# A change to a kernel

A Trainium2 kernel in raw Bass. Each change is traced through the code before it is run; then its result is given, and at the end why.

## The inputs

From the reference program:

~~~python
kernel_name = 'mk_adaln_d1_jaxref_r4_69b49a'
~~~

The reference program's inputs, by name, type and shape:

~~~text
L0_attn_out: float32 [4, 2048, 256]
L0_attn_Ww: float32 [256, 256]
L0_attn_Wr: float32 [256, 256]
L0_attn_decay: float32 [4]
L0_attn_log_alpha: float32 [4]
L0_ffn_w1_w: float32 [1024, 256]
L0_ffn_w1_s: float32 [1024]
L0_ffn_w2_w: float32 [1024, 256]
L0_ffn_w2_s: float32 [1024]
L0_ffn_h1_w: float32 [1024, 1024]
L0_ffn_h1_s: float32 [1024]
L0_ffn_h2_w: float32 [1024, 1024]
L0_ffn_h2_s: float32 [1024]
L0_ffn_w3_w: float32 [256, 1024]
L0_ffn_w3_s: float32 [256]
L0_c: float32 [4, 256]
L0_wmod: float32 [256, 1536]
~~~

## The kernel

This version passes the check below. Parts that the changes do not touch are left out, as marked.

~~~python
from contextlib import ExitStack
import numpy as np
import concourse.bass as bass
from concourse import mybir
F32 = mybir.dt.float32
F32R = mybir.dt.float32r
I32 = mybir.dt.int32
ACT = mybir.ActivationFunctionType
ALU = mybir.AluOpType
AX = mybir.AxisListType
P = 128
B, T, D = 4, 2048, 256
H, DH, C = 4, 64, 64
HID = 1024
KT = D // P
HK = HID // P
NB = B // 2
NP = NB * (H // 2)
STEPS = T // C
TOK = NB * P
HB = C // 2
SB = 8
FS = SB - 1
MASKS = 3
EPS = 1e-5
BLK_W1, BLK_W2 = 0, HK * KT
BLK_H1 = BLK_W2 + HK * KT
BLK_H2 = BLK_H1 + HK * HK
BLK_W3 = BLK_H2 + HK * HK
BLOCKS = BLK_W3 + HK * KT
SLOT = 8
SLOTS = BLOCKS // SLOT
STAGES = 4
EARLY = 2 * STAGES
CO_ID, CO_EYE = 0, P
CO_SUB = CO_EYE + SB
CO_MASK = CO_SUB + HB // SB
CO_UP = CO_MASK + MASKS * C
CO_DIST = CO_UP + C
CO_TURN = CO_DIST + 1
CO_ROW = CO_TURN + P
CO_BLK = CO_ROW + P
CO_E = CO_BLK + 2
CO_N = CO_E + 1
# ... lines 45 to 62 left out
def selectors():
    return np.repeat(np.eye(B, dtype=np.float32), C, axis=1)
def half(k):
    return slice(C * k, C * k + C)
def adaln_block(nc, x, wts, wv, wr, wmod, cT, scales, s3, decay, const, sel, out):
    pow_dram = nc.dram_tensor("decay_powers", (H, P), F32, kind="Internal").ap()
    with ExitStack() as ctx:
        def sb(name, shape, dt=F32, c=ctx):
            return c.enter_context(nc.sbuf_tensor(name, [P] + list(shape), dt))
        def sem(name):
            return ctx.enter_context(nc.semaphore(name))
        def sems(name, n):
            return [sem(f"{name}{i}") for i in range(n)]
        duo = [ctx.enter_context(nc.psum_tensor(f"duo{i}", [P, 2, 512], F32)) for i in range(2)]
        solo = [ctx.enter_context(nc.psum_tensor(f"solo{i}", [P, 512], F32)) for i in range(2)]
        mlp = [ctx.enter_context(nc.psum_tensor(f"mlp{i}", [P, 512], F32)) for i in range(2)]
# ... lines 79 to 94 left out
        state = sb("state", [NP, 2, DH])
# ... lines 96 to 114 left out
        def load_slot(sp, u):
            if u >= STAGES:
                sp.wait_ge(diff_done, u - STAGES + 1)
            sp.dma_start(wst[u % STAGES][:], wts[u]).then_inc(wst_in[u % STAGES], 16)
        def high_part(act, u):
            act.wait_ge(wst_in[u % STAGES], 16 * (u // STAGES + 1))
            act.copy(w_hi[:, SLOT * u:SLOT * (u + 1), :], wst[u % STAGES][:].rearrange("p (b n) -> p b n", n=P)).then_inc(hi_done, 1)
        def differs(dve, u):
            dve.wait_ge(hi_done, u + 1)
            if u > 0:
                dve.wait_ge(diff_done, u)
            dve.scalar_tensor_tensor(diff[:], wst[u % STAGES][:], 1.0,
                                     w_hi[:, SLOT * u:SLOT * (u + 1), :].bitcast(F32).rearrange("p b n -> p (b n)"),
                                     ALU.mult, ALU.not_equal, accum_out=slot_diff[:, u:u + 1]).then_inc(diff_done, 1)
        with ExitStack() as tmp:
# ... lines 130 to 137 left out
            NPAIR = H // 2
# ... lines 139 to 144 left out
            DEC_PAIR, DEC_ALL, DEC_ALPHA = slice(0, NPAIR), slice(NPAIR, NPAIR + H), slice(NPAIR + H, NPAIR + H + NPAIR)
            with nc.Block() as block:
# ... lines 147 to 182 left out
                def _(pool):
                    pool.wait_ge(decay_in, 16)
                    pool.wait_ge(const_in, 16)
                    pool.tensor_scalar(edec[:, 0:NPAIR + H], dec[:, 0:NPAIR + H], -1.0, None, ALU.mult).then_inc(pool_done, 1)
                    pool.tensor_copy(edec[:, DEC_ALPHA], dec[:, DEC_ALPHA]).then_inc(pool_done, 1)
                    pool.memset(chunk_decay[:], float(C)).then_inc(pool_done, 1)
# ... lines 189 to 198 left out
                def _(dve):
                    dve.wait_ge(exp_ready, 1)
                    dve.tensor_scalar(gam[:, 0:NPAIR + H], gam[:, 0:NPAIR + H], 1.0, None, ALU.add).then_inc(gamma_mid, 1)
                    dve.wait_ge(gamma_mid, 1)
                    dve.reciprocal(gam[:, 0:NPAIR + H], gam[:, 0:NPAIR + H]).then_inc(gamma_ready, 1)
# ... lines 204 to 219 left out
                    def modulation():
# ... lines 221 to 231 left out
                        dve.tensor_scalar(sgn[0:B], sgn[0:B], -1.0, None, ALU.add)
                        dve.tensor_scalar(mag[0:B], mag[0:B], 0.25, None, ALU.max).then_inc(gate_done, 1)
                        dve.wait_ge(gate_done, 2)
                        dve.tensor_tensor(g, mag[0:B], sgn[0:B], ALU.mult).then_inc(gate_done, 1)
# ... lines 236 to 281 left out
def main(nc, ctx, sb, sem, sems, env):
    (x, wts, out, duo, solo, mlp, w_hi, wv_sb, wr_sb, con, scale_sb, ca1, sa, ga, gbs, cb1, sbm, level_mask, intra_mask,
     head_decay, tail_decay, chunk_decay, minus_half, flag_i, state, rT, xin, last, act_hi, act_lo, slot_diff, any_diff, row_diff) = (env[k] for k in (
        "x", "wts", "out", "duo", "solo", "mlp", "w_hi", "wv_sb", "wr_sb", "con", "scale_sb", "ca1", "sa", "ga", "gbs", "cb1", "sbm",
        "level_mask", "intra_mask", "head_decay", "tail_decay", "chunk_decay", "minus_half", "flag_i", "state", "rT",
        "xin", "last", "act_hi", "act_lo", "slot_diff", "any_diff", "row_diff"))
# ... lines 288 to 304 left out
    gram = sb("gram", [2, NP, C])
    intra = sb("intra", [2, NP, C])
# ... lines 307 to 315 left out
    mi = sb("mi", [2 * NP, HB])
# ... lines 317 to 339 left out
    ss_floor, rinv_ready, r_ready, gah_ready, base_ready = (sem(k) for k in (
        "ss_floor", "rinv_ready", "r_ready", "gah_ready", "base_ready"))
    hT_full, hT_ready, rT_full, rT_carry, rT_ready = (sem(k) for k in ("hT_full", "hT_ready", "rT_full", "rT_carry", "rT_ready"))
    v_full, v_ready, kg_ready = sem("v_full"), sem("v_ready"), sem("kg_ready")
    keys_in, last_in = sem("keys_in"), sem("last_in")
    gram_full, intra_ready, rg_ready = sem("gram_full"), sem("intra_ready"), sem("rg_ready")
    gram_ready, silu_loaded = sems("gram_ready", 2), sem("silu_loaded")
    near_ready, cross_ready, far_ready = sem("near_ready"), sem("cross_ready"), sem("far_ready")
    low_ready, sub_ready, row_ready, term_ready = sem("low_ready"), sems("sub_ready", FS), sems("row_ready", FS), sems("term_ready", FS)
# ... lines 349 to 355 left out
    state_decayed = sem("state_decayed")
    o_state_ready, oT_ready, ao_full, ao_scaled, x1_ready = sem("o_state_ready"), sem("oT_ready"), sem("ao_full"), sem("ao_scaled"), sem("x1_ready")
    ln2_stats, ln2_mv, ln2_ve, ln2_rstd, xn2_ready = (sem(k) for k in (
        "ln2_stats", "ln2_mv", "ln2_ve", "ln2_rstd", "xn2_ready"))
    h2T_full, h2_ready, xh_ready, xl_ready = sem("h2T_full"), sem("h2_ready"), sem("xh_ready"), sem("xl_ready")
    l_full, l_act, l_ready = sems("l_full", 3), sems("l_act", 3), sems("l_ready", 3)
    prod_ready, l1_hi = sem("prod_ready"), sem("l1_hi")
    y_full, y_mid, y_ready = sems("y_full", NB), sems("y_mid", NB), sem("y_ready")
    y_out = sem("y_out")
    w_in = sem("w_in")
    y_half = sems("y_half", NB)
    layers = [(name, m) for name in ("l1", "l2", "l3") for m in range(HK)]
    mixed = [("start", 0), ("y", 0), ("ln2", 0), ("y", 1), ("values", 0), ("gram", 0), ("pred", 0)]
    between = [("intra", 0), ("fs", 0), ("fs", 1), ("fs", 2), ("fs", 3), ("expand", 0), ("n", 1), ("n", 2), None, ("n", 3), ("keys", 0), ("mi", 0), None,
               ("upd", 0), None, ("new", 0), None, ("state", 0), None, ("attn_out", 0), None, None, ("norm2", 0)]
    for k, item in enumerate(layers):
        mixed += [item] + [x for x in between[k:k + 1] if x]
    mixed += [("silu", 0)]
    next_norm = {("n", 1): "stats", ("n", 2): "norm", ("n", 3): "length", ("upd", 0): "unit"}
    slot_at = {layers[(len(layers) - 4) * i // (SLOTS - EARLY)]: EARLY + i for i in range(SLOTS - EARLY)}
    def walk(part, now_on, pre=None, split=None):
        has_att, has_mlp, has_y, has_next = now_on
        for name, k in mixed:
            if name == "y":
                if has_y:
                    part(name, k)
            elif name in ("l1", "l2", "l3", "ln2"):
                if has_mlp:
                    part(name, k)
                elif has_att and split and (name, k) in slot_at:
                    split(slot_at[name, k])
            elif has_att:
                part(name, k)
            if has_next and pre and (name, k) in next_norm:
                pre(next_norm[name, k])
    ALL = (True, True, True, True)
    def first_step(step):
        step(0, 0, (True, False, False, True))
    def run(eng, step):
        step(1, 1, (True, True, False, True))
        step(2, 0, ALL)
        with nc.Fori(2, STEPS // 2, engines=(eng.engine,), hint_back_edge=True) as i:
            step(2 * i - 1, 1, ALL)
            step(2 * i, 0, ALL)
        step(STEPS - 1, 1, (True, True, True, False))
        step(STEPS, 0, (False, True, True, False))
        step(STEPS + 1, 1, (False, False, True, False))
    def after(eng, semaphore, value):
        if not isinstance(value, int) or value > 0:
            eng.wait_ge(semaphore, value)
    def tokens(dram, c, t):
        rows = slice(t * C, (t + 1) * C) if isinstance(t, int) else bass.ds(t * C, C)
        return dram[c::2, rows, :].rearrange("b p d -> p b d")
    def grams(e):
        return duo[1][:, e, 0:NP * (C + 1)].rearrange("p (q n) -> p q n", n=C + 1)
    def nth(n, k):
        return HK * n - (HK - 1 - k)
    blocks = [(q, c, e) for q in range(NP) for c, e in ((0, 0), (1, 1), (0, 1), (1, 0))]
    quarters = [(e, q, c, i) for e in range(2) for q in range(NP) for c in range(2) for i in range(2)]
    def quarter(c, i):
        return slice(C * c + HB * i, C * c + HB * i + HB)
    def of_head(ap):
        return ap.rearrange("p (k n) -> p k n", n=HB)
    pair_of = [(b, hp) for b in range(NB) for hp in range(H // 2)]
    UNITS = 3 * HK + 2 * NB
    unit = {key: u for u, key in enumerate(layers)} | {("y", b): 3 * HK + 2 * b for b in range(NB)}
    def units_done(m, u):
        return UNITS * m - (UNITS - 1 - u)
    with nc.Block() as block:
        @block.sync
        def _(sp):
            def load(parts):
                for dst, blk, count in parts:
                    sp.dma_start(w_full[:, dst:dst + count, :],
                                 wts[blk // SLOT].rearrange("p (b n) -> p b n", n=P)[:, blk % SLOT:blk % SLOT + count, :]).then_inc(w_in, 32 // len(parts))
            def load_layers(m):
                for k in range(HK):
                    if k == 0:
                        after(sp, y_full[NB - 1], m - 1)
                    else:
                        sp.wait_ge(l_full[0], nth(m, k - 1))
                    load([(KT * i, w + KT * k, KT) for i, w in enumerate((BLK_W1, BLK_W2))])
                for i, w in ((1, BLK_H1), (2, BLK_H2)):
                    for k in range(HK):
                        if k == 0:
                            sp.wait_ge(l_full[i - 1], nth(m, HK - 1))
                        else:
                            sp.wait_ge(l_full[i], nth(m, k - 1))
                        load([(0, w + HK * k, HK)])
            def load_last(m):
                for k in range(NB):
                    if k == 0:
                        sp.wait_ge(l_full[2], nth(m, HK - 1))
                    else:
                        sp.wait_ge(y_full[k - 1], m)
                    load([(0, BLK_W3, SLOT)])
                    sp.wait_ge(y_half[k], m)
                    load([(0, BLK_W3 + SLOT, SLOT)])
            def program(general):
                run(sp, lambda *args: step(general, *args))
            kg_rows = kg[:].rearrange("p (b q) e d -> p b (q e d)", b=NB)
            def keys():
                for c in range(2):
                    sp.dma_start(kg_rows[C * c + 1:C * c + C], r[C * c:C * c + C - 1]).then_inc(keys_in, 16)
                    sp.dma_start(kg_rows[C * c:C * c + 1], last[C * c:C * c + 1]).then_inc(keys_in, 16)
            def last_token(n):
                sp.wait_ge(keys_in, 64 * (n + 1))
                for c in range(2):
                    sp.dma_start(last[C * c:C * c + 1], r[C * c + C - 1:C * c + C]).then_inc(last_in, 16)
            def load_tokens(t):
                for c in range(2):
                    sp.dma_start(xin[half(c)], tokens(x, c, t)).then_inc(x_in, 16)
            def step(general, n, g, now_on):
                has_att, has_mlp, has_y, has_next = now_on
                if has_att:
                    sp.wait_ge(base_ready, n + 1)
                    keys()
                if has_next:
                    load_tokens(n + 1)
                if has_att:
                    last_token(n)
                if has_y:
                    if general:
                        load_last(n - 1)
                    sp.wait_ge(y_ready, n - 1)
                    for c in range(2):
                        sp.dma_start(tokens(out, c, n - 2), y[half(c)]).then_inc(y_out, 16)
                if has_mlp and general:
                    load_layers(n)
            sp.wait_ge(r_ready, 1)
            keys()
            sp.wait_ge(base_ready, 1)
            load_tokens(1)
            last_token(0)
            for u in range(EARLY + STAGES, SLOTS):
                load_slot(sp, u)
            sp.wait_ge(flag_set, 1)
# ... lines 493 to 499 left out
        def _(pool):
            def rsqrt(dst, src, done):
                pool.tensor_tensor(dst[:], src[:], minus_half[:, 0:src.shape[1]], ALU.pow).then_inc(done, 1)
            def pre(name, nxt):
                if name == "stats":
                    pool.wait_ge(ln1_ve, nxt)
                    rsqrt(rstd1, ve1, ln1_rstd)
                if name == "length":
                    pool.wait_ge(ss_floor, nxt)
                    rsqrt(rinv, ssm, rinv_ready)
            def residual(nxt, now):
                pool.wait_ge(h_ready, nxt)
                pool.tensor_tensor(gah[:], h[:], ga, ALU.mult).then_inc(gah_ready, 1)
                pool.wait_ge(gah_ready, nxt)
                if now is not None:
                    pool.wait_ge(x1_ready, now)
                pool.tensor_tensor(base[:], xin[:], gah[:], ALU.add).then_inc(base_ready, 1)
            def masked(slot, mask, e):
                return pool.tensor_tensor(lv[slot][:, e].rearrange("p (b q) n -> p b (q n)", b=NB),
                                          gram[:, e].rearrange("p (b q) n -> p b (q n)", b=NB),
                                          level_mask[:, mask, e].rearrange("p q n -> p (q n)").unsqueeze(1).to_broadcast([P, NB, P]), ALU.mult)
            def step(n, g, now_on):
                now, has_next = n + 1, now_on[3]
                def part(name, k):
                    if name == "start":
                        pool.wait_ge(rT_ready, now)
                        pool.tensor_tensor(rg[:].rearrange("p (b q) c n -> p b (q c) n", b=NB),
                                           rT[:].rearrange("p (b q) c n -> p b (q c) n", b=NB)[:, :, :, 1:C + 1],
                                           head_decay[:].rearrange("p q c n -> p (q c) n").unsqueeze(1).to_broadcast([P, NB, H, C]),
                                           ALU.mult).then_inc(rg_ready, 1)
                    if name == "gram":
                        for e in range(2):
                            pool.wait_ge(gram_ready[e], now)
                            ins = masked(0, 0, e)
                        ins.then_inc(near_ready, 1)
                        for e in range(2):
                            ins = masked(1, 1, e)
                        ins.then_inc(cross_ready, 1)
                    if name == "n" and k == 1:
                        pool.wait_ge(low_ready, now)
                        for e in range(2):
                            ins = masked(0, 2, e)
                        ins.then_inc(far_ready, 1)
                    if name == "pred":
                        pool.wait_ge(inter_full, now)
                        by_head = state[:].rearrange("p (b q) c d -> p b q (c d)", b=NB)
                        pool.tensor_tensor(by_head, by_head, chunk_decay[:].unsqueeze(1).unsqueeze(3).to_broadcast([P, NB, H // 2, 2 * DH]),
                                           ALU.mult).then_inc(state_decayed, 1)
                    if name == "attn_out":
                        pool.wait_ge(ln2_ve, now)
                        rsqrt(rstd2, ve2, ln2_rstd)
                        if has_next:
                            residual(n + 2, now)
                walk(part, now_on, lambda name: pre(name, n + 2))
# ... lines 554 to 559 left out
        def _(act):
            def step(n, g, now_on):
                now = n + 1
                def part(name, k):
# ... lines 564 to 569 left out
                    if name == "gram":
                        act.wait_ge(gram_full, now)
                        for e in range(2):
                            act.copy(gram[:, e], grams(e)[:, :, 0:C]).then_inc(gram_ready[e], 1)
                    if name == "pred":
                        act.wait_ge(inter_full, now)
                        act.copy(o_state[:].rearrange("p q n -> p (q n)"), solo[1][:]).then_inc(o_state_ready, 1)
                    if name == "n" and k == 1:
                        act.wait_ge(step_full, now)
# ... lines 579 to 582 left out
                    if name == "mi":
                        act.wait_ge(mi_full, now)
                        act.copy(mi[:].rearrange("p k n -> p (k n)"), duo[0][:, 0, 0:2 * NP * HB]).then_inc(mi_ready, 1)
                    if name == "upd":
                        act.wait_ge(inv_t_ready[1], now)
                        for i in range(2):
# ... lines 589 to 596 left out
                        ins.then_inc(invT_ready, 1)
                    if name == "new":
                        act.wait_ge(vn_full, now)
                        act.copy(vn[:].rearrange("p q e n -> p (q e n)"), solo[1][:]).then_inc(vn_ready, 1)
                    if name == "ln2":
                        act.wait_ge(h2T_full, n)
                        for kt in range(KT):
                            for b in range(B):
                                cols = slice(kt * TOK + b * C, kt * TOK + b * C + C)
                                ins = act.activation(h2[:].rearrange("p k b n -> p (k b n)")[:, cols], solo[1][:, cols], ACT.Identity,
                                                     bias=sbm[:, kt, b:b + 1], scale=cb1[:, kt, b:b + 1])
                        ins.then_inc(h2_ready, 1)
                    if name == "silu":
                        after(act, silu_loaded, n)
                        act.activation(unused[:], con[:, CO_E:CO_E + 1], ACT.Silu).then_inc(silu_loaded, 1)
                    if name == "l1":
                        act.wait_ge(l_full[0], nth(n, k))
                        if k >= 2:
                            act.wait_ge(prod_ready, nth(n, k - 2))
                        act.activation(gate[k % 2][:], mlp[k % 2][:, 0:TOK], ACT.Silu,
                                       scale=scale_sb[:, 0, k:k + 1]).then_inc(l_act[0], 1)
                        for j in ([k - 1] if k > 0 else []) + ([k] if k == HK - 1 else []):
                            act.wait_ge(prod_ready, nth(n, j))
                            act.copy(act_hi[0][:, j, :], full[j % 2][:]).then_inc(l1_hi, 1)
                    if name in ("l2", "l3"):
                        layer = 1 if name == "l2" else 2
                        act.wait_ge(l_full[layer], nth(n, k))
                        if k >= 2:
                            act.wait_ge(l_ready[layer], nth(n, k - 2))
                        else:
                            act.wait_ge(l_ready[layer - 1], nth(n, HK - 2 + k))
                        s = scale_sb[:, layer + 1, k:k + 1]
                        act.activation(full[k % 2][:], mlp[k % 2][:, 0:TOK], ACT.Gelu, scale=s)
                        act.activation(act_hi[layer % 2][:, k, :], mlp[k % 2][:, 0:TOK], ACT.Gelu, scale=s).then_inc(l_act[layer], 1)
                walk(part, now_on, split=lambda slot: high_part(act, slot))
            first_step(step)
            run(act, step)
        @block.vector
        def _(dve):
            def norm_stats(src, st, mv, ve, count, stats_done, mv_done, ve_done):
                for b in range(NB):
                    ins = dve.bn_stats(st[:, b, :], src[:, b, :])
                ins.then_inc(stats_done, 1)
                dve.wait_ge(const_in, 16)
                dve.wait_ge(stats_done, count)
                for b in range(NB):
                    ins = dve.bn_aggr(mv[:, b, :], st[:, b, :])
                ins.then_inc(mv_done, 1)
                dve.wait_ge(mv_done, count)
                dve.tensor_scalar(ve[:], mv[:, :, 1], EPS, None, ALU.add).then_inc(ve_done, 1)
            def pre(name, nxt):
                if name == "stats":
                    dve.wait_ge(x_in, 32 * nxt)
                    norm_stats(xin, st1, mv1, ve1, nxt, ln1_stats, ln1_mv, ln1_ve)
                if name == "norm":
                    dve.wait_ge(ln1_rstd, nxt)
                    after(dve, base_ready, nxt - 1)
                    for b in range(NB):
                        ins = dve.scalar_tensor_tensor(h[:, b, :], xin[:, b, :], mv1[:, b, 0:1], ca1[:, b, :], ALU.subtract, ALU.mult)
                    ins.then_inc(h_mid, 1)
                    dve.wait_ge(h_mid, nxt)
                    for b in range(NB):
                        ins = dve.scalar_tensor_tensor(h[:, b, :], h[:, b, :], rstd1[:, b:b + 1], sa[:, b, :], ALU.mult, ALU.add)
                    ins.then_inc(h_ready, 1)
                    dve.wait_ge(h_ready, nxt)
                    after(dve, last_in, 32 * (nxt - 1))
                    dve.tensor_tensor(r[:], h[:], h[:], ALU.mult).then_inc(sq_ready, 1)
                    dve.wait_ge(sq_ready, nxt)
                    dve.tensor_reduce(ss[:], r[:].rearrange("p b (h d) -> p (b h) d", h=H), AX.X, ALU.add).then_inc(ss_ready, 1)
                    dve.wait_ge(ss_ready, nxt)
                    dve.tensor_scalar(ssm[:], ss[:], 1e-24, None, ALU.max).then_inc(ss_floor, 1)
                if name == "unit":
                    dve.wait_ge(rinv_ready, nxt)
                    dve.tensor_tensor(r[:].rearrange("p b (h d) -> p (b h) d", h=H), h[:].rearrange("p b (h d) -> p (b h) d", h=H),
                                      rinv[:].unsqueeze(2).to_broadcast([P, NB * H, DH]), ALU.mult).then_inc(r_ready, 1)
            def step(n, g, now_on):
                now = n + 1
                def low_part(layer, k):
                    dve.tensor_tensor(act_lo[layer % 2][:, k, :], full[k % 2][:], act_hi[layer % 2][:, k, :].bitcast(F32),
                                      ALU.subtract).then_inc(l_ready[layer], 1)
                def part(name, k):
                    if name == "start":
# ... lines 679 to 682 left out
                        dve.tensor_copy(rT_cols[:, :, 1:C + 1], duo[0][:, 1, :].rearrange("p (q n) -> p q n", n=C)).then_inc(rT_ready, 1)
                    if name == "keys":
                        dve.wait_ge(keys_in, 64 * now)
                        by_head = kg[:].rearrange("p (b q) e d -> p b (q e) d", b=NB)
# ... lines 687 to 727 left out
                    if name == "n" and k == 3:
# ... lines 729 to 731 left out
                        dve.transpose(inv_t[:].rearrange("p k n -> p (k n)"), inv[:].rearrange("p k n -> p (k n)")).then_inc(inv_t_ready[1], 1)
                    if name == "state":
                        by_chunk = "p q (c n) -> p c q n"
                        dve.wait_ge(ds_full, now)
                        dve.wait_ge(o_state_ready, now)
                        dve.tensor_tensor(oT[:].rearrange(by_chunk, c=2), o_state[:].rearrange(by_chunk, c=2),
                                          duo[0][:, :, 0:NP * C].rearrange("p c (q n) -> p c q n", n=C), ALU.add).then_inc(oT_ready, 1)
                        dve.wait_ge(state_decayed, now)
                        s = state[:].rearrange("p q c d -> p c q d")
                        dve.tensor_tensor(s, s, duo[0][:, :, NP * C:NP * C + NP * DH].rearrange("p c (q d) -> p c q d", d=DH), ALU.add).then_inc(state_ready, 1)
                    if name == "attn_out":
                        xo = x1[g]
                        dve.wait_ge(ao_full, now)
# ... lines 745 to 747 left out
                        dve.wait_ge(base_ready, now)
                        dve.tensor_tensor(xo[:], xo[:], base[:], ALU.add).then_inc(x1_ready, 1)
                        dve.wait_ge(x1_ready, now)
                        norm_stats(xo, st2, mv2, ve2, now, ln2_stats, ln2_mv, ln2_ve)
                    if name == "norm2":
                        dve.wait_ge(ln2_rstd, now)
                        for b in range(NB):
                            ins = dve.tensor_scalar(xn2[:, b, :], x1[g][:, b, :], mv2[:, b, 0:1], rstd2[:, b:b + 1], ALU.subtract, ALU.mult)
                        ins.then_inc(xn2_ready, 1)
                    if name == "ln2":
                        dve.wait_ge(h2_ready, n)
                        flat = h2[:].rearrange("p k b n -> p k (b n)")
                        dve.tensor_copy(xh[:], flat).then_inc(xh_ready, 1)
                        dve.wait_ge(xh_ready, n)
                        dve.tensor_tensor(xl[:], flat, xh[:].bitcast(F32), ALU.subtract).then_inc(xl_ready, 1)
                    if name == "l1":
                        dve.wait_ge(l_act[0], nth(n, k))
                        if k >= 2:
                            dve.wait_ge(l_ready[0], nth(n, k - 2))
                        up, s = mlp[k % 2][:, TOK:2 * TOK], scale_sb[:, 1, k:k + 1]
                        dve.scalar_tensor_tensor(full[k % 2][:], up, s, gate[k % 2][:], ALU.mult, ALU.mult).then_inc(prod_ready, 1)
                        for j in ([k - 1] if k > 0 else []) + ([k] if k == HK - 1 else []):
                            dve.wait_ge(l1_hi, nth(n, j))
                            low_part(0, j)
                    if name in ("l2", "l3"):
                        layer = 1 if name == "l2" else 2
                        dve.wait_ge(l_act[layer], nth(n, k))
                        low_part(layer, k)
                    if name == "y":
                        m = n - 1
                        dve.wait_ge(y_full[k], m)
                        if k == 0:
                            after(dve, y_out, 32 * (m - 1))
                        dve.tensor_tensor(y[:, k, :], mlp[k][:, 0:D], gbs[:, k, :], ALU.mult).then_inc(y_mid[k], 1)
                        dve.wait_ge(y_mid[k], m)
                        ins = dve.tensor_tensor(y[:, k, :], y[:, k, :], x1[g][:, k, :], ALU.add)
                        if k == NB - 1:
                            ins.then_inc(y_ready, 1)
                walk(part, now_on, lambda name: pre(name, n + 2), lambda slot: differs(dve, slot))
            for name in ("stats", "norm", "unit"):
                pre(name, 1)
            first_step(step)
            dve.wait_ge(diff_done, SLOTS)
            dve.tensor_reduce(any_diff[:], slot_diff[:], AX.X, ALU.max).then_inc(flag_col, 1)
            dve.wait_ge(flag_row, 1)
            dve.tensor_reduce(row_diff[0:1, :], mlp[1][0:1, 0:P], AX.X, ALU.max).then_inc(flag_max, 1)
            dve.wait_ge(flag_max, 1)
            dve.tensor_scalar(flag_i[0:1, :], row_diff[0:1, :], 0.0, None, ALU.is_gt).then_inc(flag_set, 1)
            run(dve, step)
        @block.tensor
        def _(pe):
            def program(general):
                run(pe, lambda *args: step(general, *args))
            def step(general, n, g, now_on):
                now, has_mlp = n + 1, now_on[1]
                def weights_in(m, u):
                    pe.wait_ge(w_in, 32 * units_done(m, u))
                def product(dst, w, parts, is_first, is_last):
                    for i, part in enumerate(parts):
                        general_ops = (w[1], part.bitcast(F32)) if general else (w[0], part)
                        mm = pe.matmul(dst, *general_ops, start=is_first and i == 0, stop=is_last and i == 1)
                    return mm
                def layer(name, k):
                    bank = mlp[k % 2]
                    if name == "l1":
                        if k == 0:
                            pe.wait_ge(xl_ready, n)
                            after(pe, y_mid[0], n - 1)
                        if k == 1:
                            after(pe, y_mid[1], n - 1)
                        if k >= 2:
                            pe.wait_ge(prod_ready, nth(n, k - 2))
                        if general:
                            weights_in(n, unit[name, k])
                        for i, w in enumerate((BLK_W1, BLK_W2)):
                            for j in range(KT):
                                mm = product(bank[:, i * TOK:(i + 1) * TOK], (w_hi[:, w + KT * k + j, :], w_full[:, KT * i + j, :]),
                                             (xh[:, j, :], xl[:, j, :]), j == 0, j == KT - 1)
                        mm.then_inc(l_full[0], 1)
                    if name in ("l2", "l3"):
                        i = 1 if name == "l2" else 2
                        hi, lo = act_hi[(i - 1) % 2], act_lo[(i - 1) % 2]
                        w = (BLK_H1 if i == 1 else BLK_H2) + HK * k
                        if k < 2:
                            pe.wait_ge(prod_ready if i == 1 else l_act[i - 1], nth(n, HK - 2 + k))
                        if k >= 2:
                            pe.wait_ge(l_act[i], nth(n, k - 2))
                        if general:
                            weights_in(n, unit[name, k])
                        for j in range(HK):
                            if k == 0:
                                pe.wait_ge(l_ready[i - 1], nth(n, j))
                            mm = product(bank[:, 0:TOK], (w_hi[:, w + j, :], w_full[:, j, :]), (hi[:, j, :], lo[:, j, :]), j == 0, j == HK - 1)
                        mm.then_inc(l_full[i], 1)
                def last_layer(k):
                    m = n - 1
                    hi, lo = act_hi[0], act_lo[0]
                    rows = slice(k * P, (k + 1) * P)
                    if k == 0:
                        pe.wait_ge(l_act[2], nth(m, HK - 2))
                    for j in range(HK):
                        if k == 0:
                            pe.wait_ge(l_ready[2], nth(m, j))
                        u, first = unit["y", k] + j // (HK // 2), KT * (j % (HK // 2))
                        if general and first == 0:
                            weights_in(m, u)
                        w3 = w_hi[:, BLK_W3 + KT * j:BLK_W3 + KT * (j + 1), :].rearrange("p a n -> p (a n)")
                        w3_full = w_full[:, first:first + KT, :].rearrange("p a n -> p (a n)")
                        for i, part in enumerate((hi, lo)):
                            ops = (part[:, j, rows].bitcast(F32), w3_full) if general else (part[:, j, rows], w3)
                            mm = pe.matmul(mlp[k][:, 0:D], *ops, start=j == 0 and i == 0, stop=j == HK - 1 and i == 1)
                        if general and j == HK // 2 - 1:
                            mm.then_inc(y_half[k], 1)
                    mm.then_inc(y_full[k], 1)
                def part(name, k):
                    if name in ("l1", "l2", "l3"):
                        layer(name, k)
                    if name == "y":
                        last_layer(k)
                    if name == "start":
# ... lines 868 to 872 left out
                        mm.then_inc(hT_full, 1)
                        pe.wait_ge(r_ready, now)
                        for q, (b, hp) in enumerate(pair_of):
                            mm = pe.transpose(duo[0][:, 1, q * P:(q + 1) * P], r[:, b, hp * P:(hp + 1) * P], ident)
                        mm.then_inc(rT_full, 1)
                    if name == "values":
                        pe.wait_ge(hT_ready, now)
                        for b in range(NB):
                            for kt in range(KT):
                                mm = pe.matmul(solo[0][:, b * D:(b + 1) * D], hT[:, kt, b, :], wv_sb[:, kt, :], start=kt == 0, stop=kt == KT - 1)
                        mm.then_inc(v_full, 1)
                    if name == "gram":
                        pe.wait_ge(const_in, 16)
                        pe.wait_ge(rT_ready, now)
# ... lines 887 to 889 left out
                    if name == "pred":
                        pe.wait_ge(const_in, 16)
                        pe.wait_ge(hT_ready, now)
                        for q, c, e in blocks:
                            mm = pe.matmul(duo[0][half(c), e, q * DH:(q + 1) * DH], rT[half(e), q, c, 0:C],
                                           state[half(e), q, c, :], start=True, stop=True)
                        mm.then_inc(pred_full, 1)
                        pe.wait_ge(const_in, 16)
                        pe.wait_ge(rg_ready, now)
                        if has_mlp:
                            pe.wait_ge(h2_ready, n)
                        for q, c, e in blocks:
                            mm = pe.matmul(solo[1][half(e), (2 * q + c) * C:(2 * q + c + 1) * C], state[half(e), q, c, :],
                                           rg[half(e), q, c, :], start=True, stop=True)
                        mm.then_inc(inter_full, 1)
                    if name == "n":
                        pe.wait_ge(const_in, 16)
                        if k == 1:
                            pe.wait_ge(cross_ready, now)
                            pe.wait_ge(inv_t_ready[0], now)
# ... lines 910 to 914 left out
                        for e, q, c, i in quarters:
                            rows, m = quarter(c, i), e * NP + q
                            def out(bank):
                                return of_head(bank[rows, 0:2 * NP * HB])[:, m, :]
                            if k == 1:
                                mm = pe.matmul(out(duo[0][:, 0, :]), inv_t[rows, m, :], lv[1][rows, e, q, HB * i:HB * (i + 1)], start=True, stop=True)
# ... lines 921 to 948 left out
                    if name == "new":
# ... lines 950 to 958 left out
                        mm.then_inc(vn_full, 1)
                    if name == "state":
                        pe.wait_ge(const_in, 16)
                        pe.wait_ge(kg_ready, now)
                        pe.wait_ge(vn_ready, now)
                        for q, c, e in blocks:
                            pe.matmul(duo[0][half(e), c, q * C:(q + 1) * C], vn[half(c), q, e, :], intra[half(c), e, q, :], start=True, stop=True)
                        for q, c, e in blocks:
                            mm = pe.matmul(duo[0][half(e), c, NP * C + q * DH:NP * C + (q + 1) * DH], kg[half(c), q, e, :],
                                           vn[half(c), q, e, :], start=True, stop=True)
                        mm.then_inc(ds_full, 1)
                    if name == "attn_out":
                        pe.wait_ge(oT_ready, now)
                        for b in range(NB):
                            for hp in range(H // 2):
                                mm = pe.matmul(duo[1][:, 0, b * D:(b + 1) * D], oT[:, b * (H // 2) + hp, :], wr_sb[:, hp, :],
                                               start=hp == 0, stop=hp == H // 2 - 1)
                        mm.then_inc(ao_full, 1)
                    if name == "ln2":
                        pe.wait_ge(xn2_ready, n)
                        for kt in range(KT):
                            for b in range(NB):
                                mm = pe.transpose(solo[1][:, (kt * NB + b) * P:(kt * NB + b + 1) * P], xn2[:, b, kt * P:(kt + 1) * P], ident)
                        mm.then_inc(h2T_full, 1)
                walk(part, now_on)
            first_step(lambda *args: step(False, *args))
            pe.wait_ge(flag_col, 1)
            pe.transpose(mlp[1][0:1, 0:P], any_diff[:], ident).then_inc(flag_row, 1)
            pe.wait_ge(flag_set, 1)
# ... lines 988 to 992 left out
INPUTS = ("x", "wts", "wv", "wr", "wmod", "cT", "scales", "s3", "decay", "const", "sel")
def kernel(**inputs):
# ... lines 995 to 997 left out
    def turned(w):
        o, i = w.shape
        return w.reshape(o // P, P, i // P, P).transpose(3, 0, 2, 1).reshape(P, -1, P)
    w3 = a["ffn_w3_w"].reshape(KT, P, HK, P).transpose(3, 2, 0, 1).reshape(P, -1, P)
    blocks = np.concatenate([turned(a["ffn_w1_w"]), turned(a["ffn_w2_w"]), turned(a["ffn_h1_w"]), turned(a["ffn_h2_w"]), w3], 1)
# ... lines 1003 to 1020 left out
    aps = [nc.dram_tensor(f"in_{k}", arrays[k].shape, F32, kind="ExternalInput").ap() for k in INPUTS]
    out = nc.dram_tensor("out_y", (B, T, D), F32, kind="ExternalOutput").ap()
# ... lines 1023 to 1026 left out
~~~

## The check

Each version is built for the chip and then run in the instruction-level simulator with its race detector on. The run must end, and the outputs must be finite and agree with the reference within bounds. A version can fail by a data race, a semaphore race, a deadlock, NaN or inf, wrong values, a read of memory that it has not written, or a refusal by the build. The simulator fills memory that was never written with NaN and refuses most reads of bytes that still belong to an earlier tile. The race detector takes semaphore waits and drains, with what follows from them, as order. Queue order serves between TensorE's matmuls and transposes, except in the row-tile case below; on another engine it does not order a compute instruction's write after an earlier compute instruction's read, whatever the distance. It also counts as data races, when nothing orders them, two engines on one PSUM bank and 32-partition quadrant, reads included; two matmuls from different row tiles of one tiling mode into one bank and quadrant; and two Pool instructions in which different Q7 cores both read or both write the same 16 partitions, the cores being counted from each operand's start partition. A wait on an engine's compute instruction covers its earlier compute instructions. Most reads of SBUF or PSUM bytes last written under another tensor's name are refused, padding included.

## Change 1, to the kernel above

~~~diff
--- before.py
+++ after.py
@@ -365,29 +365,49 @@
     w_in = sem("w_in")
     y_half = sems("y_half", NB)
     layers = [(name, m) for name in ("l1", "l2", "l3") for m in range(HK)]
-    mixed = [("start", 0), ("y", 0), ("ln2", 0), ("y", 1), ("values", 0), ("gram", 0), ("pred", 0)]
-    between = [("intra", 0), ("fs", 0), ("fs", 1), ("fs", 2), ("fs", 3), ("expand", 0), ("n", 1), ("n", 2), None, ("n", 3), ("keys", 0), ("mi", 0), None,
-               ("upd", 0), None, ("new", 0), None, ("state", 0), None, ("attn_out", 0), None, None, ("norm2", 0)]
-    for k, item in enumerate(layers):
-        mixed += [item] + [x for x in between[k:k + 1] if x]
-    mixed += [("silu", 0)]
-    next_norm = {("n", 1): "stats", ("n", 2): "norm", ("n", 3): "length", ("upd", 0): "unit"}
-    slot_at = {layers[(len(layers) - 4) * i // (SLOTS - EARLY)]: EARLY + i for i in range(SLOTS - EARLY)}
+    CUT = 1
+    late = [("l3", m) for m in range(CUT, HK)]
+    between = {
+        ("l3", 1): [("gram", 0), ("pred", 0), ("values", 0)],
+        ("l3", 2): [("intra", 0)],
+        ("l3", 3): [("fs", 0)],
+        ("l3", 4): [("fs", 1)],
+        ("l3", 5): [("fs", 2), ("ln2", 0)],
+        ("l3", 6): [("fs", 3)],
+        ("l3", 7): [("parts", 0), ("silu", 0), ("y", 0), ("expand", 0), ("y", 1)],
+        ("l1", 4): [("n", 1)],
+        ("l1", 7): [("n", 2)],
+        ("l2", 1): [("n", 3)],
+        ("l2", 2): [("keys", 0), ("mi", 0)],
+        ("l2", 3): [("upd", 0)],
+        ("l2", 4): [("new", 0)],
+        ("l2", 5): [("state", 0)],
+        ("l2", 6): [("attn_out", 0)],
+        ("l3", 0): [("norm2", 0)],
+    }
+    mixed = [("start", 0)]
+    for item in late + layers[:len(layers) - len(late)]:
+        mixed += [item] + between.get(item, [])
+    next_norm = {("l1", 7): "stats", ("l2", 1): "norm", ("l2", 3): "square", ("l2", 5): "length", ("l2", 7): "unit"}
+    in_order = late + layers[:len(layers) - len(late)]
+    slot_at = {in_order[(len(layers) - 4) * i // (SLOTS - EARLY)]: EARLY + i for i in range(SLOTS - EARLY)}
     def walk(part, now_on, pre=None, split=None):
         has_att, has_mlp, has_y, has_next = now_on
         for name, k in mixed:
-            if name == "y":
+            if name == "y" or (name, k) in late:
                 if has_y:
                     part(name, k)
-            elif name in ("l1", "l2", "l3", "ln2"):
+            elif name in ("l1", "l2", "l3", "ln2", "parts", "silu"):
                 if has_mlp:
                     part(name, k)
-                elif has_att and split and (name, k) in slot_at:
-                    split(slot_at[name, k])
             elif has_att:
                 part(name, k)
+            if has_att and not has_mlp and split and (name, k) in slot_at:
+                split(slot_at[name, k])
             if has_next and pre and (name, k) in next_norm:
                 pre(next_norm[name, k])
+    def of_step(name, k, n):
+        return n - 1 if (name, k) in late else n
     ALL = (True, True, True, True)
     def first_step(step):
         step(0, 0, (True, False, False, True))
@@ -436,12 +456,16 @@
                         sp.wait_ge(l_full[0], nth(m, k - 1))
                     load([(KT * i, w + KT * k, KT) for i, w in enumerate((BLK_W1, BLK_W2))])
                 for i, w in ((1, BLK_H1), (2, BLK_H2)):
-                    for k in range(HK):
+                    for k in range(HK if i == 1 else CUT):
                         if k == 0:
                             sp.wait_ge(l_full[i - 1], nth(m, HK - 1))
                         else:
                             sp.wait_ge(l_full[i], nth(m, k - 1))
                         load([(0, w + HK * k, HK)])
+            def load_late(m):
+                for k in range(CUT, HK):
+                    sp.wait_ge(l_full[2], nth(m, k - 1))
+                    load([(0, BLK_H2 + HK * k, HK)])
             def load_last(m):
                 for k in range(NB):
                     if k == 0:
@@ -469,13 +493,15 @@
                 has_att, has_mlp, has_y, has_next = now_on
                 if has_att:
                     sp.wait_ge(base_ready, n + 1)
-                    keys()
                 if has_next:
                     load_tokens(n + 1)
                 if has_att:
+                    sp.wait_ge(r_ready, n + 1)
+                    keys()
                     last_token(n)
                 if has_y:
                     if general:
+                        load_late(n - 1)
                         load_last(n - 1)
                     sp.wait_ge(y_ready, n - 1)
                     for c in range(2):
@@ -607,7 +633,7 @@
                                                      bias=sbm[:, kt, b:b + 1], scale=cb1[:, kt, b:b + 1])
                         ins.then_inc(h2_ready, 1)
                     if name == "silu":
-                        after(act, silu_loaded, n)
+                        after(act, silu_loaded, n - 1)
                         act.activation(unused[:], con[:, CO_E:CO_E + 1], ACT.Silu).then_inc(silu_loaded, 1)
                     if name == "l1":
                         act.wait_ge(l_full[0], nth(n, k))
@@ -619,12 +645,12 @@
                             act.wait_ge(prod_ready, nth(n, j))
                             act.copy(act_hi[0][:, j, :], full[j % 2][:]).then_inc(l1_hi, 1)
                     if name in ("l2", "l3"):
-                        layer = 1 if name == "l2" else 2
-                        act.wait_ge(l_full[layer], nth(n, k))
+                        layer, m = (1 if name == "l2" else 2), of_step(name, k, n)
+                        act.wait_ge(l_full[layer], nth(m, k))
                         if k >= 2:
-                            act.wait_ge(l_ready[layer], nth(n, k - 2))
+                            act.wait_ge(l_ready[layer], nth(m, k - 2))
                         else:
-                            act.wait_ge(l_ready[layer - 1], nth(n, HK - 2 + k))
+                            act.wait_ge(l_ready[layer - 1], nth(m, HK - 2 + k))
                         s = scale_sb[:, layer + 1, k:k + 1]
                         act.activation(full[k % 2][:], mlp[k % 2][:, 0:TOK], ACT.Gelu, scale=s)
                         act.activation(act_hi[layer % 2][:, k, :], mlp[k % 2][:, 0:TOK], ACT.Gelu, scale=s).then_inc(l_act[layer], 1)
@@ -658,6 +684,7 @@
                     for b in range(NB):
                         ins = dve.scalar_tensor_tensor(h[:, b, :], h[:, b, :], rstd1[:, b:b + 1], sa[:, b, :], ALU.mult, ALU.add)
                     ins.then_inc(h_ready, 1)
+                if name == "square":
                     dve.wait_ge(h_ready, nxt)
                     after(dve, last_in, 32 * (nxt - 1))
                     dve.tensor_tensor(r[:], h[:], h[:], ALU.mult).then_inc(sq_ready, 1)
@@ -754,7 +781,7 @@
                         for b in range(NB):
                             ins = dve.tensor_scalar(xn2[:, b, :], x1[g][:, b, :], mv2[:, b, 0:1], rstd2[:, b:b + 1], ALU.subtract, ALU.mult)
                         ins.then_inc(xn2_ready, 1)
-                    if name == "ln2":
+                    if name == "parts":
                         dve.wait_ge(h2_ready, n)
                         flat = h2[:].rearrange("p k b n -> p k (b n)")
                         dve.tensor_copy(xh[:], flat).then_inc(xh_ready, 1)
@@ -770,8 +797,8 @@
                             dve.wait_ge(l1_hi, nth(n, j))
                             low_part(0, j)
                     if name in ("l2", "l3"):
-                        layer = 1 if name == "l2" else 2
-                        dve.wait_ge(l_act[layer], nth(n, k))
+                        layer, m = (1 if name == "l2" else 2), of_step(name, k, n)
+                        dve.wait_ge(l_act[layer], nth(m, k))
                         low_part(layer, k)
                     if name == "y":
                         m = n - 1
@@ -784,7 +811,7 @@
                         if k == NB - 1:
                             ins.then_inc(y_ready, 1)
                 walk(part, now_on, lambda name: pre(name, n + 2), lambda slot: differs(dve, slot))
-            for name in ("stats", "norm", "unit"):
+            for name in ("stats", "norm", "square", "unit"):
                 pre(name, 1)
             first_step(step)
             dve.wait_ge(diff_done, SLOTS)
@@ -799,7 +826,7 @@
             def program(general):
                 run(pe, lambda *args: step(general, *args))
             def step(general, n, g, now_on):
-                now, has_mlp = n + 1, now_on[1]
+                now, has_att = n + 1, now_on[0]
                 def weights_in(m, u):
                     pe.wait_ge(w_in, 32 * units_done(m, u))
                 def product(dst, w, parts, is_first, is_last):
@@ -809,6 +836,7 @@
                     return mm
                 def layer(name, k):
                     bank = mlp[k % 2]
+                    m = of_step(name, k, n)
                     if name == "l1":
                         if k == 0:
                             pe.wait_ge(xl_ready, n)
@@ -829,14 +857,14 @@
                         hi, lo = act_hi[(i - 1) % 2], act_lo[(i - 1) % 2]
                         w = (BLK_H1 if i == 1 else BLK_H2) + HK * k
                         if k < 2:
-                            pe.wait_ge(prod_ready if i == 1 else l_act[i - 1], nth(n, HK - 2 + k))
+                            pe.wait_ge(prod_ready if i == 1 else l_act[i - 1], nth(m, HK - 2 + k))
                         if k >= 2:
-                            pe.wait_ge(l_act[i], nth(n, k - 2))
+                            pe.wait_ge(l_act[i], nth(m, k - 2))
                         if general:
-                            weights_in(n, unit[name, k])
+                            weights_in(m, unit[name, k])
                         for j in range(HK):
                             if k == 0:
-                                pe.wait_ge(l_ready[i - 1], nth(n, j))
+                                pe.wait_ge(l_ready[i - 1], nth(m, j))
                             mm = product(bank[:, 0:TOK], (w_hi[:, w + j, :], w_full[:, j, :]), (hi[:, j, :], lo[:, j, :]), j == 0, j == HK - 1)
                         mm.then_inc(l_full[i], 1)
                 def last_layer(k):
@@ -896,8 +924,6 @@
                         mm.then_inc(pred_full, 1)
                         pe.wait_ge(const_in, 16)
                         pe.wait_ge(rg_ready, now)
-                        if has_mlp:
-                            pe.wait_ge(h2_ready, n)
                         for q, c, e in blocks:
                             mm = pe.matmul(solo[1][half(e), (2 * q + c) * C:(2 * q + c + 1) * C], state[half(e), q, c, :],
                                            rg[half(e), q, c, :], start=True, stop=True)
@@ -975,6 +1001,8 @@
                                                start=hp == 0, stop=hp == H // 2 - 1)
                         mm.then_inc(ao_full, 1)
                     if name == "ln2":
+                        if has_att:
+                            pe.wait_ge(o_state_ready, now)
                         pe.wait_ge(xn2_ready, n)
                         for kt in range(KT):
                             for b in range(NB):
~~~

### Trace

1. Hunks in order.
   - `mixed`/`between` become a keyed schedule: l3 tiles 1..7 of MLP n-1 open step n, then l1 0..7, l2 0..7, l3 0. `ln2` splits into `ln2` and `parts`. `gram` and `pred` precede `values`. `next_norm` gains "square".
   - `walk` gates late tiles on `has_y` and moves `split` out.
   - SP: `load_layers` loads one l3 tile, `load_late` is new, and `keys()` moves behind `r_ready`.
   - ACT: the silu count becomes n-1, and l2/l3 counts use `of_step`.
   - DVE: `square`, `parts`, `of_step`.
   - PE: `of_step`, `has_att`; the `h2_ready` wait leaves `pred`, and an `o_state_ready` wait enters `ln2` (PSUM `solo[1]`).
   - Partly left out: constants, kernel, modulation, part, step, tables.

2. Gating. Step 1 has `has_y` False, so late tiles with m=0 never run; l1, l2 and l3 0 run with m=1. Step 2 runs l3 1 with m=1, where `nth(1,1)`=2 on `l_full[2]`. Step STEPS runs late m=STEPS-1 and its own l3 0. Step STEPS+1 has only `has_y`, and runs l3 1..7 and y with m=STEPS. Each tile runs once, in 0..7 order, so the counts match.

3. Weight slots in step 0. W1 and W2 have 16 blocks each, H1 and H2 64 each, W3 16: 176 blocks, 22 slots, EARLY=8, so 14 remain. Indices 20*i//14 are 0,1,2,4,5,7,8,10,11,12,14,15,17,18: distinct and rising along `in_order`. The unconditional `if has_att and not has_mlp and split` fires for l1..l3 alike. Slot 12 is loaded after `last_token(0)`, which waits only for DMAs, so `diff_done` advances.

4. `w_in` order. Units are l1 0–7, l2 8–15, l3 16–23, y 24–27. SP loads 0..16 in step m, then 17..23 by `load_late(m)`, then y, then `load_layers(m+1)`. The first late load waits `l_full[2]` for tile 0, so w_full has been consumed. Could SP block before it on `r_ready` n+1? That increment comes from DVE `unit` at l2 7 of step n-1, which does not need l3 1. No cycle there.

5. `keys()` now. The old order got r through `base_ready`; `unit` now follows `attn_out`, so that would no longer cover r. `sp.wait_ge(r_ready, n + 1)` closes it. Is `last` landed? The r write passes `after(dve, last_in, 32 * (nxt - 1))`, so `r_ready` n+1 carries `last_in` 32n. The kg overwrite still follows `base_ready` n+1, which follows `x1_ready`, `ao_full` and PE's earlier `state` matmuls.

6. r overwritten by `square` in step n, nxt=n+2. It waits `last_in` 32(n+1), after `last_token(n)` waited `keys_in` 64(n+1); both DMA reads are finished. SP issues these before `load_late`, so DVE cannot be stuck behind weights. The next `keys()` increments need `r_ready` n+2, after DVE's `keys` wait: no mixed count.

7. Norm chain. For n=1, `stats` at l1 7 needs `x_in` 96, and `load_tokens(2)` supplies the third 32. Pool `length` at l2 5 finds `ss_floor` from DVE `square` at l2 3. `unit` waits `rinv_ready`. The starting tuple has "square" before "unit". h is rewritten at l2 1 after `base_ready` nxt-1, and PE's transposes of h precede the rT results DVE consumes in `start`. Pool `residual` at l2 6 comes after `h_ready` at l2 1.

8. `solo[1]`. In step n, `pred` writes it; the earlier content was vn, whose ACT copy PE waited for through `vn_ready` in `state`. Then `ln2` at l3 5 overwrites it: `pe.wait_ge(o_state_ready, now)` orders ACT's o_state copy first. Next, `new` at l2 4 overwrites it: does ACT still read h2T? PE l1 0 waits `xl_ready` n, which follows `h2_ready` n. In step STEPS no attention part runs, and vn was consumed earlier. Deleting the old wait leaves no printed gap; whether a hidden `expand` matmul touches this bank is not shown.

9. `ln2`, `parts` and xh. `xn2_ready` n comes from `norm2` in step n-1. ACT's `ln2` follows PE's, and DVE `parts` follows ACT's. xh and xl were last read by l1 of n-1, whose `l_full[0]` DVE reached through `l_act[0]`. xn2 is rewritten at l3 0, after DVE has consumed results of l1 matmuls that PE issued after `ln2`. Matmuls complete in program order, per the Trainium skill's TensorE page.

10. mlp banks, full and act_hi. l3 1 writes mlp[1] after `l_act[1]` tile 7. y 0 writes mlp[0] after `l_act[2]` tile 6 and waits each `l_ready[2]` before its matmuls of that tile; tile 7's `l_ready[2]` also implies its ACT read of mlp[1], covering y 1. l1 0 and 1 wait `y_mid`. DVE's l1 write to full[0] waits `l_act[0]`, behind PE's y, which waited all `l_ready[2]`, so the low parts are done. act_hi[0] is rewritten by l1 only after PE has passed y.

11. duo[0] reuse by the earlier `start`. DVE `state` reads it at l2 5. PE l3 0 of that step waits `l_ready[1]` through tile 7, a later DVE instruction than the state add, so its reads are covered. After step 0, `flag_set` does this. The state read in `pred` is covered by PE's `rT_ready` wait in `gram`.

12. x1[g]. y 1 reads it at l3 7 and `attn_out` writes it at l2 6 on the same engine. `ao_full` comes after PE waited `prod_ready` of later DVE work, which orders the write after the read. The `y_mid` wait alone would not have covered the last add.

13. `values` after `pred`. hT is stable until the next `hT_full`, which PE issues after `values`. Would a hidden DVE `pred` consumer wait on v? If v is copied by ACT, ACT's `gram` and `pred` do not depend on DVE work past `start`, so it would progress. The copying lines are left out.

14. silu. It ran n times before step n; now steps 1..STEPS, so n-1 before step n, matching `after(act, silu_loaded, n - 1)`. PE's `has_mlp` has no remaining printed use.

15. Weighing. No printed line leaves an access unordered or a wait short. The riskiest new access is the `ln2` transpose into `solo[1]` after `pred`, closed by `pe.wait_ge(o_state_ready, now)` and, on the far side, by l1 0's `xl_ready`. The residual risk is in left-out `values`, `expand` and `n` lines. The forecast is a pass.

Verdict before the run: it passes the check (chance of passing: 82 in 100).

### Result

The version passed the check. It also gave the right result on a Trainium2 chip.

## Why change 1 passed

A near version failed with a data race:

~~~text
RaceCondition: Single-core race (core 0)
READ(r) without proper synchronization with prior op WRITE(r) which is DVE instruction #210, but this READ is only synchronized with DVE instructions through #208. The current op is SDMA packets on HWDGE queue of SP (qSPDynamicHW) engines 0,1,2,3,4,5,6,7,8 (#45 on engine 0).
Prior Instruction I-2410 : DVE TensorTensor wait:S[rinv_ready]>=3 out=[dt.float32@r_set:[[512, 128], [1, 512]]] in=[dt.float32@h_set:[[512, 128], [1, 512]], dt.float32@rinv_set:[[8, 128], [1, 8], [0, 64]]] op=AluOpType.mult  update:S[r_ready]++1
[cut]
~~~

From that version to this one:

~~~diff
--- before.py
+++ after.py
@@ -494,8 +494,9 @@
                 if has_att:
                     sp.wait_ge(base_ready, n + 1)
-                    keys()
                 if has_next:
                     load_tokens(n + 1)
                 if has_att:
+                    sp.wait_ge(r_ready, n + 1)
+                    keys()
                     last_token(n)
                 if has_y:
~~~

A place that this reschedule can break is the SP queue's DMA read of `r`. The change moves the row normalisation `unit` (which writes `r` and increments `r_ready`) to after `("l2", 7)`, while `residual`, which increments `base_ready`, still runs in `attn_out`, now at `("l2", 6)`. So `base_ready` at n+1 no longer implies that `r` is written. In the kernel before the change `unit` ran at `("upd", 0)`, and DVE then ran the `x1_ready` add in `attn_out`; in steps with attention, Pool's `base` waits `x1_ready`, so `base_ready` carried the `r` write to SP.

The line that keeps the new schedule right is `sp.wait_ge(r_ready, n + 1)` directly before `keys()`. The near version lacks it and calls `keys()` after `base_ready` alone. Its message names the pair: the SP DMA's READ(r) against DVE #210, the TensorTensor with `S[rinv_ready]>=3` and `S[r_ready]++1`, which is `unit` with nxt=3; the read is ordered only through DVE #208.

The deciding rule comes from the message and from the Trainium skill's page "Trainium Architecture — The Big Picture", by which engines run in parallel and synchronize only through semaphores: a DMA that reads what another engine wrote needs a wait that covers that producer's completion. The passing version ran in the simulator and on the chip; no chip run of the near version is shown.

The trace in hindsight. Step 5 decided it: `unit` follows `attn_out`, so `base_ready` no longer covers `r`, and the `r_ready` wait closes it; the near version's message is that gap. Step 3 recounts right (176 blocks, 22 slots, 14 remaining). Step 15 ranked `solo[1]` riskiest; that access is closed by the `o_state_ready` wait, but the near version broke at `r` instead. Steps 8, 13 and 15 rested on left-out lines (`expand`, the v copy, `n`); the pass settles those doubts for the simulator's run, and the chip run gave the right result.

To carry over. When a reschedule moves a producer later than the instruction whose semaphore used to imply it, check each DMA reader of that buffer for a wait that covers the producer's completion.
